# A change to a kernel

A Trainium2 kernel in raw Bass. Each change is traced through the code before it is run; then its result is given, and at the end why.

## The inputs

From the reference program:

~~~python
kernel_name = 'mk_perceiver_d4_seqx_r8_a6d029'
~~~

The reference program's inputs, by name, type and shape:

~~~text
x: float32 [32, 32, 128]
ctx_1024: float32 [32, 257, 128]
fside_Bx16xSxS2_0: float32 [32, 16, 32, 257]
mask_BxS2_bk1: bool [32, 257]
L0_xattn_Wk: float32 [128, 128]
L0_xattn_Wv: float32 [128, 128]
L0_xattn_bv: float32 [128]
L0_xattn_Wq: float32 [128, 128]
L0_xattn_bq: float32 [128]
L0_xattn_Wo: float32 [128, 128]
L0_xattn_bo: float32 [128]
L0_attn_Wq: float32 [128, 128]
L0_attn_Wk: float32 [128, 128]
L0_attn_Wv: float32 [128, 128]
L0_attn_Wg: float32 [128, 128]
L0_attn_Wo: float32 [128, 128]
L0_attn_gamma: float32 [128]
L0_attn_beta: float32 [128]
L0_ffn_Wg: float32 [128, 8]
L0_ffn_Ws1: float32 [128, 256]
L0_ffn_Ws3: float32 [128, 256]
L0_ffn_Ws2: float32 [256, 128]
L0_ffn_We1: float32 [8, 128, 256]
L0_ffn_We3: float32 [8, 128, 256]
L0_ffn_We2: float32 [8, 256, 128]
L1_xattn_Wq: float32 [128, 1024]
L1_xattn_Wkv: float32 [128, 2048]
L1_xattn_Wo: float32 [1024, 128]
L1_xattn_bo: float32 [128]
L1_attn_wq: float32 [128, 128]
L1_attn_wk: float32 [32, 128]
L1_attn_wv: float32 [32, 128]
L1_attn_wo: float32 [128, 128]
L1_ffn_gate_w: float32 [128, 4]
L1_ffn_gate_b: float32 [4]
L1_ffn_dp_w1: float32 [128, 64]
L1_ffn_dp_b1: float32 [64]
L1_ffn_dp_w2: float32 [64, 1]
L1_ffn_dp_b2: float32 [1]
L1_ffn_ew1: float32 [4, 128, 256]
L1_ffn_eb1: float32 [4, 256]
L1_ffn_ew2: float32 [4, 256, 128]
L1_ffn_eb2: float32 [4, 128]
L2_xattn_Wq: float32 [128, 128]
L2_xattn_Wk: float32 [128, 128]
L2_xattn_Wv: float32 [128, 128]
L2_xattn_Wo: float32 [128, 128]
L2_xattn_W1: float32 [512, 128]
L2_xattn_b1: float32 [512]
L2_xattn_W2: float32 [128, 512]
L2_xattn_b2: float32 [128]
L2_xattn_g1: float32 [128]
L2_xattn_be1: float32 [128]
L2_xattn_g2: float32 [128]
L2_xattn_be2: float32 [128]
L2_attn_Wq: float32 [128, 128]
L2_attn_bq: float32 [128]
L2_attn_Wk: float32 [128, 128]
L2_attn_bk: float32 [128]
L2_attn_Wv: float32 [128, 128]
L2_attn_bv: float32 [128]
L2_attn_Wo: float32 [128, 128]
L2_attn_bo: float32 [128]
L2_attn_rel_bias: float32 [32, 16]
L2_attn_W1: float32 [128, 128]
L2_attn_b1: float32 [128]
L2_attn_W2: float32 [128, 128]
L2_attn_b2: float32 [128]
L2_ffn_Wg: float32 [4, 128, 4]
L2_ffn_bg: float32 [4, 4]
L2_ffn_W1: float32 [4, 128, 512]
L2_ffn_b1: float32 [4, 512]
L2_ffn_W2: float32 [4, 512, 128]
L2_ffn_b2: float32 [4, 128]
L3_xattn_Wq: float32 [128, 128]
L3_xattn_bq: float32 [128]
L3_xattn_Wk: float32 [128, 128]
L3_xattn_bk: float32 [128]
L3_xattn_Wv: float32 [128, 128]
L3_xattn_bv: float32 [128]
L3_xattn_Wo: float32 [128, 128]
L3_xattn_bo: float32 [128]
L3_attn_W_qkv: float32 [384, 128]
L3_attn_W_proj: float32 [128, 128]
L3_attn_b_proj: float32 [128]
L3_attn_ln_gamma: float32 [128]
L3_attn_ln_beta: float32 [128]
L3_attn_spatial_centers: float32 [128, 2]
L3_ffn_U1: float32 [128, 32]
L3_ffn_V1: float32 [32, 512]
L3_ffn_b1: float32 [512]
L3_ffn_U2: float32 [512, 32]
L3_ffn_V2: float32 [32, 128]
L3_ffn_b2: float32 [128]
~~~

## The kernel

This version passes the check below. Parts that the changes do not touch are left out, as marked.

~~~python
from contextlib import ExitStack
import concourse.bass as bass
from concourse import mybir
F32 = mybir.dt.float32
I32 = mybir.dt.int32
ALU = mybir.AluOpType
ACT = mybir.ActivationFunctionType
AX = mybir.AxisListType.X
P = 128
B = 32
S = 32
NT = B * S // P
TOK = B * S
KEYS = 257
KPAD = 260
H = 16
HG = 4
DK = 8
FQ = P + 1
DH1 = 64
UNIT = 256
# ... lines 22 to 27 stand in the diff
    groups = {
# ... lines 29 to 66 left out
    def up(self, name, k=1):
        self.n[name] = self.n.get(name, 0) + k
        return self.value(name)
# ... lines 70 to 83 left out
def perceiver(nc, ctxT, ctxN, fside, mask, wpack, wrows, l1x_w, units, relb, x_in, out):
    ctx = ExitStack()
    with ctx:
        def sb(name, shape, dt=F32):
# ... lines 88 to 95 left out
        ZT = sb("ZT", [P, TOK])
        OT = sb("OT", [P, TOK])
        ACC = sb("ACC", [P, NT, P])
        ACCB = sb("ACCB", [P, NT, P])
        CTX = sb("CTX", [P, 2, 2592])
        WB = sb("WB", [P, 2, WCOLS])
# ... lines 102 to 104 left out
        SM = sb("SM", [P, 1456])
# ... lines 106 to 111 stand in the diff
        def w(name):
            a, n = SPANS[name]
            return W[:, a:a + n]
        def row(name):
            return RB[:, ROWS.index(name), :]
        def rows_t(name, nt=NT):
            return row(name).unsqueeze(1).broadcast_to([P, nt, P])
        def flat_rows(name):
            return row(name).unsqueeze(1).broadcast_to([P, NT, P])
        def col(name, n=1):
            a = SPANS["cols"][0] + COLS[name]
            return W[:, a:a + n]
        def ar(a, n):
            return AR[:, a:a + n]
# ... lines 126 to 128 left out
        names = """act_ran dve_ran pool_ran
# ... lines 130 to 147 left out
            ck_ready ck_taken ck_taken_d ck_taken_p cq_ready cq_taken  cv_ready cv_taken c_vb_ready
# ... lines 149 to 155 stand in the diff
        l0_at = lambda s: CTX[:, s % 6, 0:l0_size] if s % 6 < 2 else ar(7172 + l0_size * (s % 6 - 2), l0_size)
# ... lines 157 to 159 left out
        l0_qp = ar(0, TOK)
        l0_qt = ar(TOK, TOK)
        l0_p = [ar(2048 + KEYS * k, KEYS) for k in range(4)]
# ... lines 163 to 199 left out
        x_u = ar(10004, 96).rearrange("p (h n) -> p h n", h=3)
# ... lines 201 to 206 stand in the diff
        c_last = SM[0:32, 924:1052]
# ... lines 208 to 212 left out
        c_q = ar(0, TOK)
# ... lines 214 to 223 left out
        c_rt = ACCB[:, 0:4, :].rearrange("p t n -> p (t n)")
# ... lines 225 to 227 left out
        r_by_bucket = ACCB[:, 0, :].rearrange("p (m k) -> p m k", m=4)
# ... lines 229 to 242 stand in the diff
        tile_of = lambda a: lambda t: a[:, t, :]
# ... lines 244 to 246 left out
        f_pt = ar(3072, TOK)
# ... lines 248 to 264 left out
        def _(sp):
            seen = Tally(sp)
            sp.dma_start(X[:, :, :], x_in).then_inc(sig["x_landed"], 16)
            a, cols = SPANS["group_first"]
            sp.dma_start(W[:, a:a + cols], wpack[:, a:a + cols]).then_inc(sig["w_first"], 16)
            sp.dma_start(c_last, ctxN[:, 2 * P:KEYS, 0:P].rearrange("b j f -> b (j f)"))\
                .then_inc(sig["last_landed"], 16)
            def load_units(layer, trips=1):
                u0, nu = FF_UNITS[layer]
                if seen.n.get("down_ready"):
                    sp.wait_ge(sig["down_ready"], seen.up("down_ready", 0))
                def load(u, q, free):
                    if free:
                        sp.wait_ge(sig["down_ready"], seen.up("down_ready", 2))
# ... lines 279 to 303 left out
            def l0_load(s):
                if s >= 6:
                    sp.wait_ge(sig["l0s_u"], s - 5)
                if s >= L0_TURNED:
                    src = ctxT[4 * s:4 * s + 4, :, :].rearrange("j p k -> p j k")
                    sp.dma_start(l0_cT[s], src).then_inc(sig[f"keys_landed{s - L0_TURNED}"], 16)
                src = ctxN[4 * s:4 * s + 4, 0:2 * P, :].rearrange("j (p c) f -> p j (c f)", c=2)
                sp.dma_start(l0_cn[s].rearrange("p j c f -> p j (c f)"), src)                    .then_inc(sig[f"l0_rows_landed{s % 6}"], 16)
            for s in range(L0X_STEPS):
                l0_load(s)
            sp.wait_ge(sig["w_l0"], 16)
            load_units("l0f")
            def l1_load(b, k, free):
                if free:
                    sp.wait_ge(sig["yu_ready"], seen.up("yu_ready"))
                    sp.wait_ge(sig["yl_ready"], seen.up("yl_ready"))
                d = sig[f"ctx_landed{k}"]
                sp.dma_start(c_T[k], ctxT[bass.ds(b, 1), :, :].rearrange("j p k -> (j p) k")).then_inc(d, 16)
                src = ctxN[bass.ds(b, 1), 0:2 * P, :].rearrange("j (c p) f -> (j p) c f", c=2)
                sp.dma_start(c_N[k], src).then_inc(d, 16)
                src = ctxN[bass.ds(b, 1), 2 * P:KEYS, :].rearrange("j p f -> (j p) f").broadcast_to([P, FQ])
                sp.dma_start(y_last[k], src).then_inc(d, 16)
# ... lines 326 to 328 left out
            sp.wait_ge(sig["l0s_u"], L0X_STEPS)
# ... lines 330 to 333 left out
            def x_load(b, k, free, with_bias):
                if free:
                    sp.wait_ge(sig["xmax"], seen.up("xmax", 2))
                    sp.wait_ge(sig["xs_ready"], seen.up("xs_ready", 2))
                d = sig[f"ctx_landed{k}"]
                sp.dma_start(c_T[k], ctxT[bass.ds(b, 1), :, :].rearrange("j p k -> (j p) k")).then_inc(d, 16)
                if with_bias:
                    src = fside[bass.ds(b, 1), :, :].rearrange("j (g p) k -> (j p) g k", g=HG)
                    sp.dma_start(c_F[k], src).then_inc(d, 16)
# ... lines 343 to 349 left out
            sp.wait_ge(sig["yu_ready"], seen.up("yu_ready", 0))
            x_loads(True)
            load_units("l2x")
            def kv_load(b0, n, name):
                slot = kv_slot(b0)
                dst = CTX[:, :, :].rearrange("p a n -> p (a n)")[:, KPAD * slot:KPAD * (slot + n)]
                sp.dma_start(dst.rearrange("p (j k) -> p j k", j=n), ctxT[b0:b0 + n, :, :].rearrange("j p k -> p j k"))\
                    .then_inc(sig[name], 16)
            sp.wait_ge(sig["xmax"], seen.up("xmax", 0))
# ... lines 359 to 370 stand in the diff
                sp.dma_start(*to_tokens(u)).then_inc(sig["pair_out_landed"], 16)
            load_units("l2f")
            sp.wait_ge(sig["kv_ready"], 48)
            for b in range(LIVE):
                x_load(b, b % 4, b >= 4, False)
            load_units("l3f")
            sp.wait_ge(sig["w_l3"], 16)
            u0, v2 = FF_UNITS["l3f"][0], SPANS["l3f_v2"][0]
            for c in range(4):
                r = slice(32 * c, 32 * c + 32)
                src = units[u0 + c // 2:u0 + c // 2 + 1, 0:32, P * (c % 2):P * (c % 2) + P]
                sp.dma_start(V1R[r, :], src.rearrange("u p n -> (u p) n")).then_inc(sig["rank_landed"], 16)
                if c:
                    sp.dma_start(W[r, v2:v2 + P], wpack[0:32, v2:v2 + P]).then_inc(sig["rank_landed"], 16)
            for a, b, ready, k in ((0, 4, "out_d", 1), (4, 6, "out_a", 1), (6, 8, "out_d", 2)):
                sp.wait_ge(sig[ready], k)
                sp.dma_start(out[:, a:b, :], X[:, a:b, :]).then_inc(sig["out_landed"], 16)
            sp.wait_ge(sig["out_landed"], 48)
        @block.tensor
        def _(pe):
            seen = Tally(pe)
            bank = lambda k: PS[:, k, :]
# ... lines 393 to 402 left out
            def keep_clock(k, times, cols=512):
                for _ in range(times):
                    pe.matmul(PS[:, k, 0:cols], ident, W[:, 0:cols], start=True, stop=True, skip_group_check=True)
            def half_taken(hh):
                name = ("turned_a", "turned_d")[hh]
                pe.wait_ge(sig[name], seen.up(name))
# ... lines 409 to 420 left out
            def project(src, weight, halves=None):
                for t in range(NT):
                    if halves and t % 4 == 0:
                        halves(t // 4)
                    m = pe.matmul(PS[:, 6 + t // 4, 128 * (t % 4):128 * (t % 4) + 128],
                                  src[:, P * t:P * t + P], weight, start=False, stop=True, skip_group_check=True)
                    if t % 4 == 3:
                        m.then_inc(sig["proj_ready"], 1)
# ... lines 429 to 431 left out
                def up(q, hh, first=False):
                    if hh == 0:
                        pe.wait_ge(sig[f"unit_landed{q}"], seen.up(f"unit_landed{q}", 16))
                    for c in range(2):
                        if not first:
                            pe.wait_ge(sig["h_ready"], seen.up("h_ready"))
                        m = pe.matmul(bank(2 * c), WB[:, q, 128 * c:128 * c + 128],
                                      src[:, 512 * hh:512 * hh + 512], start=True, stop=True)
                        if gated:
                            m = pe.matmul(bank(2 * c + 1), WB[:, q, UNIT + 128 * c:UNIT + 128 * c + 128],
                                          src[:, 512 * hh:512 * hh + 512], start=True, stop=True)
                        m.then_inc(sig["up_ready"], 1)
# ... lines 444 to 735 left out
            def taken(*names):
                for name in names:
                    pe.wait_ge(sig[name], seen.up(name))
# ... lines 739 to 747 left out
            def c_scores(half, groups, query, causal=False):
                for tt in range(4):
                    for b in range(4):
                        for g in groups:
                            r = slice(32 * g, 32 * g + 32)
                            n = 16 * half + 4 * tt + b
                            m = pe.matmul(c_out_at(half, b, g)[:, P * tt:P * tt + P], query(n)[r],
                                          c_kb[r, P * n:P * n + P], start=not causal, stop=True,
# ... lines 756 to 762 stand in the diff
                    m = pe.transpose(PS[:, u if to is None else to, P * tt:P * tt + P], c_p[u][:, P * tt:P * tt + P],
# ... lines 764 to 773 left out
            def c_weigh(u):
# ... lines 775 to 786 left out
                if u % 4 == 2:
                    m.then_inc(sig["c_values"], 1)
# ... lines 789 to 809 left out
            def self_attention(q, k, v, o, wrote, causal, bias=None):
# ... lines 811 to 818 left out
                def keys(bank_k, part):
# ... lines 820 to 858 left out
                if bias:
                    pe.wait_ge(sig["bias_ready"], bias)
# ... lines 861 to 872 left out
            def kv_project(b, k):
                pe.matmul(PS[:, k, 0:KEYS], w("l3x_k"), kv_T[kv_slot(b)][:, 0:KEYS], start=True, stop=True)\
                    .then_inc(sig["kv_ready"], 1)
                for c in range(2):
                    m = pe.matmul(PS[:, k + 1, P * c:P * c + P], kv_T[kv_slot(b)][:, P * c:P * c + P], w("l3x_v"),
                                  start=True, stop=True)
                m.then_inc(sig["kv_ready"], 1)
# ... lines 880 to 918 stand in the diff
                c_turn(0)
# ... lines 920 to 960 left out
            def cross(kname, vname, biased, src, bias=None):
# ... lines 962 to 1038 left out
                def x_stored(b):
                    q = b % 2
                    keys = kv_k(b) if b >= LIVE else None
# ... lines 1042 to 1056 left out
                if biased:
                    x_four(first=True)
                    seen.loop(B // 4 - 2, {f"ctx_landed{k}": 32 for k in range(4)} |
                              {"xmax": 8, "xexp": 16, "xsum_spread": 8, "xt_ready": 12} |
                              {k: 4 for k in "xk_taken xv_taken xqb xpt_a xpt_d".split()}, lambda i: x_four())
                    x_four(last=True)
                    x_turn(1, 0, last=True)
                    x_turn(1, 1, last=True)
# ... lines 1065 to 1072 stand in the diff
                    x_turn(1, 1, last=True)
                    x_pv(2, values=kv_v(B - 2))
                    x_pv(3, values=kv_v(B - 1))
                seen.up("xt_ready", 3)
                seen.up("xmax", 2 if biased else 2 * B)
                if bias:
                    pe.wait_ge(sig["bias_ready"], bias)
# ... lines 1080 to 1094 left out
            wide(2, w("l2a_q"), XNT, True).then_inc(sig["lin_ready"], 1)
            wide(4, w("l2a_k"), XNT).then_inc(sig["lin_ready"], 1)
            wide(6, w("l2a_v"), XNT).then_inc(sig["lin_ready"], 1)
            pair_attention()
            pe.wait_ge(sig["c_pt_taken"], 16)
            pe.wait_ge(sig["sum_ready"], 1)
# ... lines 1101 to 1122 stand in the diff
                turn(XN) if r == 0 else turn(ACC, "down_used")
                src = XNT if r == 0 else ZT
                def gates():
                    for t in range(NT):
                        m = pe.matmul(PS[:, 6, 4 * t:4 * t + 4], src[:, P * t:P * t + P],
# ... lines 1128 to 1133 stand in the diff
            pe.wait_ge(sig["w_l3"], 16)
# ... lines 1135 to 1137 left out
            project(OT, w("l3x_o"))
            keep_clock(2, 1)
            self_attention("l3a_q", "l3a_k", 1, "l3a_o", 5, False, 10)
            turn(XN)
            for hh in range(2):
                half_taken(hh)
                pe.matmul(bank(2 + hh), VW[:, 3, :], XNT[:, 512 * hh:512 * hh + 512], start=True, stop=True)\
                    .then_inc(sig["lin_ready"], 1)
# ... lines 1146 to 1156 left out
            pe.wait_ge(sig["rank_landed"], 16 * 7)
# ... lines 1158 to 1197 left out
        def _(act):
            seen = Tally(act)
            def f(o, i, fn=ACT.Identity, **k):
                return act.activation(o, i, fn, **k)
# ... lines 1202 to 1232 left out
            def ff(layer, gates=None, between=None):
                gated, fn, _ = LAYERS_FF[layer]
                nu = FF_UNITS[layer][1]
                def half(q, hh, landed=False):
# ... lines 1237 to 1244 left out
                    for c in range(2):
# ... lines 1246 to 1248 left out
                        f(f_h[hh][:, c, :], PS[:, 2 * c, :], fn,
                                 bias=WB[:, q, 3 * UNIT + c:3 * UNIT + c + 1]).then_inc(sig["h_ready"], 1)
# ... lines 1251 to 1437 left out
            def c_weighed(half):
                act.wait_ge(sig["c_values"], seen.up("c_values"))
                act.copy(c_un[half], PS[:, 4 * half, :]).then_inc(sig["c_un_taken"], 1)
                act.wait_ge(sig["c_un_taken"], seen.up("c_un_taken"))
            def self_attention(scale, second_norm=False):
                norm(carried_tile, XN)
                turned(XNT[:, :])
                if second_norm:
                    act.wait_ge(sig["second_var"], 1)
                    f(second, second, ACT.Sqrt, bias=eps_col).then_inc(sig["second_std"], 1)
# ... lines 1448 to 1451 left out
                for half in range(2):
# ... lines 1453 to 1457 left out
                    f(c_q[:, 512 * half:512 * half + 512], PS[:, 4, :], scale=scale).then_inc(sig["cq_taken"], 1)
# ... lines 1459 to 1462 left out
                for hh, name in enumerate(("x_half_a", "x_half_d")):
                    act.copy(flat(X)[:, 512 * hh:512 * hh + 512], PS[:, 6 + hh, :]).then_inc(sig[name], 1)
# ... lines 1465 to 1493 left out
            def entropy():
                act.wait_ge(sig["gate_entropy"], seen.up("gate_entropy"))
                f(g_z[:, 2, :], g_z[:, 1, :], ACT.Exp, scale=-1.0).then_inc(sig["gate_act"], 1)
                act.wait_ge(sig["gate_act"], seen.up("gate_act"))
# ... lines 1498 to 1506 stand in the diff
                    act.wait_ge(sig["xk_ready"], seen.up("xk_ready"))
                    f(x_k[k % 2], PS[:, 0, 0:KEYS], bias=col(bk) if bk else 0.0).then_inc(sig["xk_taken"], 1)
# ... lines 1509 to 1559 left out
            turned(ZT[:, :], LAYERS_FF["l2x"][1], scale=z_scale, bias=z_shift)
# ... lines 1561 to 1564 left out
            act.wait_ge(sig["lin_ready"], seen.up("lin_ready"))
# ... lines 1566 to 1590 stand in the diff
                name = "ck_taken" if h else "act_ran"
# ... lines 1592 to 1603 left out
            act.wait_ge(sig["c_out"], 4)
# ... lines 1605 to 1619 stand in the diff
                f(g_e[:, 0:32], g_e[:, 0:32], ACT.Exp).then_inc(sig["gate_act"], 1)
                act.wait_ge(sig["gate_act"], seen.up("gate_act"))
                prepare(LAYERS_FF["l2f"][1])
            for r in range(4):
                turned(XNT[:, :] if r == 0 else ZT[:, :], LAYERS_FF["l2f"][1])
# ... lines 1625 to 1631 left out
            act.wait_ge(sig["lin_ready"], seen.up("lin_ready"))
            seen.up("lin_ready")
            act.copy(f_pt[:, 0:512], PS[:, 2, :]).then_inc(sig["lin_taken"], 1)
            act.wait_ge(sig["lin_taken"], seen.up("lin_taken"))
            for hh in range(2):
                for c in range(4):
                    act.wait_ge(sig["up_ready"], seen.up("up_ready"))
                    f(r_h[hh][c], PS[:, r_up[hh][c], :], LAYERS_FF["l3f"][1],
                      bias=WB[:, c // 2, 3 * UNIT + c % 2:3 * UNIT + c % 2 + 1]).then_inc(sig["h_ready"], 1)
                    act.wait_ge(sig["h_ready"], seen.up("h_ready"))
            act.wait_ge(sig["down_ready"], seen.up("down_ready", 2))
            act.copy(ZT[:, 512:768], PS[:, 5, 0:256]).then_inc(sig["turned_a"], 1)
            act.wait_ge(sig["turned_a"], seen.up("turned_a"))
            act.wait_ge(sig["proj_ready"], 2 * 9 + 2)
            act.copy(flat(X)[:, 512:768], PS[:, 7, 0:256]).then_inc(sig["out_a"], 1)
            act.wait_ge(sig["out_a"], 1)
        @block.vector
        def _(dve):
            seen = Tally(dve)
            def tt(o, a, b, op):
                return dve.tensor_tensor(o, a, b, op)
# ... lines 1653 to 1725 left out
                dve.tensor_reduce(g_m, rk, AX, ALU.add).then_inc(sig["dve_ran"], 1)
# ... lines 1727 to 1735 left out
                dve.tensor_reduce(g_m, gl, AX, ALU.max).then_inc(sig["dve_ran"], 1)
# ... lines 1737 to 1739 left out
            def ff(layer, into=ACC, middle=None):
                gated, _, weighed = LAYERS_FF[layer]
                u0, nu = FF_UNITS[layer]
                def hidden(hh):
# ... lines 1744 to 1895 left out
                dve.tensor_scalar(lq[:, t4, :], PS[:, b4, 0:256], 0.0, None, ALU.max).then_inc(sig["dve_ran"], 1)
# ... lines 1897 to 1907 left out
            dve.tensor_reduce(r1, qk.rearrange("p (m d) -> p m d", d=DK), AX, ALU.add).then_inc(sig["dve_ran"], 1)
# ... lines 1909 to 1913 left out
            dve.tensor_reduce(r2, qs.rearrange("p (m d) -> p m d", d=DK), AX, ALU.add).then_inc(sig["dve_ran"], 1)
            dve.wait_ge(sig["dve_ran"], seen.up("dve_ran"))
            dve.tensor_scalar(r2, r2, 1e-6, None, ALU.add).then_inc(sig["dve_ran"], 1)
# ... lines 1917 to 1939 left out
            dve.tensor_copy(g_l, g_e).then_inc(sig["dve_ran"], 1)
            dve.wait_ge(sig["dve_ran"], seen.up("dve_ran"))
            rank_gates(8, w("rank_low8"))
            dve.tensor_scalar(g_rank, g_rank, 2.0, None, ALU.is_lt).then_inc(sig["dve_ran"], 1)
# ... lines 1944 to 1946 left out
                dve.tensor_scalar(f_w[:, :, 0:8], f_w[:, :, 0:8], 1.0 / 3.0, None, ALU.mult).then_inc(sig["dve_ran"], 1)
# ... lines 1948 to 1955 left out
            dve.tensor_scalar(y_hi, MK[:, :, :], 10.0, -5.0, ALU.mult, ALU.add).then_inc(sig["dve_ran"], 1)
# ... lines 1957 to 2015 left out
                dve.tensor_reduce(c_max[u], src, AX, ALU.max).then_inc(sig["dve_ran"], 1)
# ... lines 2017 to 2043 left out
            def c_values(k, halves=(0, 1)):
                for half in halves:
                    dve.wait_ge(sig["cv_ready"], seen.up("cv_ready"))
                    dve.transpose(c_vc[:, 512 * half:512 * half + 512], PS[:, k + half, :]).then_inc(sig["cv_taken"], 1)
                    dve.wait_ge(sig["cv_taken"], seen.up("cv_taken"))
            def attend(pairs=False, then=None):
                if not pairs:
# ... lines 2051 to 2058 left out
                    c_values(2)
                    seen.up("x_half_d")
                    if then:
                        then()
# ... lines 2063 to 2069 stand in the diff
                c_sums(7)
                c_close(1, pairs)
# ... lines 2072 to 2090 left out
            dve.tensor_scalar(z(1), z(0), -1.0, None, ALU.mult).then_inc(sig["dve_ran"], 1)
# ... lines 2092 to 2094 left out
            dve.tensor_scalar(z(0), z(0), 0.0, None, ALU.max).then_inc(sig["dve_ran"], 1)
# ... lines 2096 to 2099 left out
            dve.tensor_scalar(z(0), z(0), 0.5, 1.0 / 1.5, ALU.subtract, ALU.mult).then_inc(sig["dve_ran"], 1)
            dve.wait_ge(sig["dve_ran"], seen.up("dve_ran"))
            dve.tensor_scalar(z(0), z(0), 0.0, 1.0, ALU.max, ALU.min).then_inc(sig["dve_ran"], 1)
            dve.wait_ge(sig["dve_ran"], seen.up("dve_ran"))
            dve.tensor_scalar(z(0), z(0), 3.0, 1.0, ALU.mult, ALU.add).then_inc(sig["dve_ran"], 1)
            dve.wait_ge(sig["dve_ran"], seen.up("dve_ran"))
            dve.tensor_scalar(z(1), z(0), 1.5, 1.0, ALU.is_ge, ALU.add).then_inc(sig["dve_ran"], 1)
            dve.wait_ge(sig["dve_ran"], seen.up("dve_ran"))
            dve.tensor_scalar(z(4), z(0), 2.5, None, ALU.is_gt).then_inc(sig["dve_ran"], 1)
# ... lines 2109 to 2111 left out
            dve.tensor_scalar(z(4), z(0), 3.5, None, ALU.is_ge).then_inc(sig["dve_ran"], 1)
# ... lines 2113 to 2116 left out
            tt(rk, rk, z(1).unsqueeze(2).broadcast_to([P, NT, 4]), ALU.is_lt).then_inc(sig["dve_ran"], 1)
# ... lines 2118 to 2130 left out
            def cross(biased, bv):
                dve.wait_ge(sig["last_ready"], seen.up("last_ready"))
                if biased:
                    dve.tensor_copy(z_scale, PS[:, 7, P:P + 1]).then_inc(sig["dve_ran"], 1)
                    dve.tensor_copy(z_shift, PS[:, 7, 2 * P:2 * P + 1]).then_inc(sig["dve_ran"], 1)
# ... lines 2136 to 2220 left out
                if bv:
                    dve.tensor_scalar(OT[:, :], OT[:, :], col(bv), None, ALU.add).then_inc(sig["x_out"], 1)
# ... lines 2223 to 2232 left out
            tt(flat(ACC), PSF[:, 3072:4096], flat_rows("l2x_b2"), ALU.add).then_inc(sig["acc_ready"], 1)
# ... lines 2234 to 2247 left out
            stats(tile_of(X), range(4, NT))
# ... lines 2249 to 2269 stand in the diff
            seen.up("dve_ran")
            for h in (2, 3):
                name = "ck_taken_d" if h == 3 else "dve_ran"
# ... lines 2273 to 2291 stand in the diff
                if hh == 0:
# ... lines 2293 to 2302 left out
            dve.tensor_copy(flat(ACC), flat(XN)).then_inc(sig["dve_ran"], 1)
# ... lines 2304 to 2314 left out
                dve.tensor_scalar(g_rank[:, 0:32], g_rank[:, 0:32], 2.0, None, ALU.is_lt).then_inc(sig["dve_ran"], 1)
# ... lines 2316 to 2336 left out
                dve.wait_ge(sig["second_root"], 1)
# ... lines 2338 to 2344 stand in the diff
            dve.tensor_copy(ZT[:, 0:512], PS[:, 4, :]).then_inc(sig["down_used"], 1)
# ... lines 2346 to 2349 left out
            dve.tensor_copy(ZT[:, 768:1024], PS[:, 4, 0:256]).then_inc(sig["down_used"], 1)
# ... lines 2351 to 2355 left out
        def _(pool):
# ... lines 2357 to 2364 left out
            def bias(name):
# ... lines 2366 to 2375 left out
            for g in ("l0", "l1", "l2", "l3"):
                a, cols = SPANS["group_" + g]
                if g == "l1":
                    pool.dma_start(RB[:, 1:, :], wrows[:, 1:, :].rearrange("a r n -> (a) r n")
                                   .broadcast_to([P, len(ROWS) - 1, P])).then_inc(sig["rows_landed"], 16)
# ... lines 2381 to 2385 left out
            for j in range(4):
                pool.dma_start(r_raw[32 * j:32 * j + 32], relb.broadcast_to([32, 512])).then_inc(sig["relb_landed"], 16)
# ... lines 2388 to 2539 left out
            bias("l2x_be2")
# ... lines 2541 to 2543 left out
            pool.wait_ge(sig["z_scaled"], 1)
# ... lines 2545 to 2560 stand in the diff
                pool.tensor_scalar(keys[:, :, h], of, w("mask4")[:, h:h + 1], None, ALU.mult)\
                    .then_inc(sig["ck_taken_p" if h == 3 else "pool_ran"], 1)
                if h < 3:
                    seen.up("pool_ran")
            pool.wait_ge(sig["ck_taken_p"], 1)
# ... lines 2566 to 2572 stand in the diff
                    pool.wait_ge(sig["turned"], 2 * 16)
                    pool.tensor_tensor(X[:, :, :], X[:, :, :], ACC[:, :, :], ALU.add).then_inc(sig["sum_ready"], 1)
# ... lines 2575 to 2577 left out
            bias("l3x_bo")
            spread(True)
            normed(16)
            pool.tensor_tensor(x_shift, row("l3a_lnb"), row("l3a_bp"), ALU.add).then_inc(sig["pool_ran"], 1)
# ... lines 2582 to 2600 left out
def kernel(**inputs):
# ... lines 2602 to 2608 left out
    def put(name, m):
        at, n = SPANS[name]
        m = np.asarray(m)
        wp[:m.shape[0], at:at + m.shape[1]] = m
# ... lines 2613 to 2634 left out
    put("l1f_gate", a["L1_ffn_gate_w"])
    put("l1f_dp1", a["L1_ffn_dp_w1"])
    put("l1f_dp2", a["L1_ffn_dp_w2"])
    for c in "qkvo":
        put("l2x_" + c, a["L2_xattn_W" + c].T)
        put("l3x_" + c, a["L3_xattn_W" + c].T)
    by_feature = np.arange(P).reshape(16, 8).T.reshape(-1)
# ... lines 2642 to 2648 stand in the diff
    put("onehot", np.tile(one_hot_buckets().reshape(32, 1024), (4, 1)))
    put("l2f_gate", np.concatenate(list(a["L2_ffn_Wg"]), 1))
    for i, c in enumerate("qkv"):
        put("l3a_" + c, a["L3_attn_W_qkv"][128 * i:128 * i + 128].T)
    put("l3a_o", a["L3_attn_W_proj"].T)
    put("l3f_u1", a["L3_ffn_U1"])
    put("l3f_v2", a["L3_ffn_V2"])
# ... lines 2656 to 2745 left out
~~~

## The check

Each version is built for the chip and then run in the instruction-level simulator with its race detector on. The run must end, and the outputs must be finite and agree with the reference within bounds. A version can fail by a data race, a semaphore race, a deadlock, NaN or inf, wrong values, a read of memory that it has not written, or a refusal by the build. The simulator fills memory that was never written with NaN and refuses most reads of bytes that still belong to an earlier tile.

## Change 1, to the kernel above

~~~diff
--- before.py
+++ after.py
@@ -22,6 +22,7 @@
 WCOLS = 3 * UNIT + 2
 LN_EPS = 1e-5
 LIVE = 8
+KV_EARLY = 8
 KV = 513
 L0X_STEPS = B // 4
 def weight_plan():
@@ -106,6 +107,8 @@
         AR = sb("AR", [P, 24624])
         MK = sb("MK", [P, 3, B], I32)
         VW = sb("VW", [P, 4, P])
+        dram = nc.dram_tensor("pair_dram", (3, P, TOK), F32, kind="Internal").ap()
+        pair_dram = [dram[k] for k in range(3)]
         V1R = sb("V1R", [P, P])
         PS = ctx.enter_context(nc.psum_tensor("PS", [P, 8, 512], F32))
         PSF = PS[:, :, :].rearrange("p b n -> p (b n)")
@@ -149,7 +152,7 @@
             c_scores c_shift c_exp c_rec c_turned c_pt_taken c_values c_un_taken c_spread c_rec_turned c_rec_taken c_select c_out
             second_var second_std second_root
             kv_ready kv_taken kv_taken_a
-            pair_staged pair_staged_d pair_v pair_q pair_landed pair_out_landed pair_pool bias_turned bias_taken_r rank_landed""".split()
+            pair_staged pair_staged_d pair_sent pair_sent_k pair_landed pair_v pair_out_landed pair_out_pool bias_turned rank_landed""".split()
         sig = {n: ctx.enter_context(nc.semaphore(n)) for n in names}
         block = ctx.enter_context(nc.Block())
         l0_size = 4 * KPAD + 8 * FQ
@@ -201,6 +204,11 @@
         x_at = lambda g: 256 * (g % 2) + P * (g // 2)
         x_bank = lambda g: 2 + 2 * (g % 2) + g // 2
         kv_T = [CTX[:, :, :].rearrange("p a n -> p (a n)")[:, KPAD * j:KPAD * j + KPAD] for j in range(19)]
+        kv_order = [20 + n for n in range(12)] + [LIVE + n for n in range(12)]
+        kv_bank = lambda m: 2 * (m % 3) if m < 12 else 2 + 2 * (m % 2)
+        def kv_counts(m):
+            d = 2 * KV_EARLY + (2 * (m + 1) if m < 6 else 12 + min(m - 5, 6))
+            return d, 0 if m < 6 else m - 5 if m < 12 else 6 + 2 * (m - 11)
         kv_slot = lambda b: b - 20 if b >= 20 else b + 4 if b < 15 else b - 15
         kv_k = lambda b: ar(12312 + KV * (b - LIVE), KEYS)
         kv_v = lambda b: ar(12312 + KV * (b - LIVE) + KEYS, 256).rearrange("p (c n) -> p c n", c=2)
@@ -229,14 +237,15 @@
         r_small = ACCB[:, 1, 0:32]
         second = SM[:, 728:736]
         x_shift = Y[:, 0, :]
-        c_v = ar(17408, TOK)
-        c_tokens = ar(2048, 3072)
-        c_pairs = ar(14336, 3072)
-        staged = lambda k: c_tokens.rearrange("p (u k x) -> p k u x", u=H, k=3)[:, k]
-        pair_part = lambda k: c_pairs.rearrange("p (c k m) -> p k m c", c=H, k=3)[:, k]
-        def to_pairs(u):
-            return (c_pairs[DK * u:DK * u + DK, :].rearrange("i (c y) -> i c y", c=H),
-                    c_tokens[:, 192 * u:192 * u + 192])
+        c_wide = ar(1024, P)
+        c_tokens = [ar(a, TOK) for a in (2048, 3072, 6144)]
+        c_pairs = [ar(14336 + TOK * k, TOK) for k in range(3)]
+        pair_part = lambda k: c_pairs[k].rearrange("p (c m) -> p m c", c=H)
+        def sent(k):
+            return (pair_dram[k].rearrange("(u i) (c x) -> (i c) u x", u=H, c=H),
+                    c_tokens[k].rearrange("p (u x) -> p u x", u=H))
+        def to_pairs(k):
+            return c_pairs[k], pair_dram[k]
         def to_tokens(u):
             return ZT[:, 64 * u:64 * u + 64], OT[DK * u:DK * u + DK, :].rearrange("i (c x) -> i c x", c=H)
         flat = lambda a: a[:, :, :].rearrange("p t n -> p (t n)")
@@ -359,12 +368,21 @@
             sp.wait_ge(sig["xs_ready"], seen.up("xs_ready", 0))
             kv_load(20, 12, "keys_landed0")
             kv_load(8, 7, "keys_landed1")
+            sp.wait_ge(sig["pair_staged"], 1)
+            sp.dma_start(*sent(0)).then_inc(sig["pair_sent"], 16)
+            sp.wait_ge(sig["pair_staged_d"], 1)
+            sp.dma_start(*sent(1)).then_inc(sig["pair_sent_k"], 16)
+            sp.wait_ge(sig["pair_sent"], 16)
+            sp.dma_start(*to_pairs(0)).then_inc(sig["pair_landed"], 16)
             sp.wait_ge(sig["pair_staged"], 2)
-            sp.wait_ge(sig["pair_staged_d"], 1)
-            for u in (8, 9, 10, 11, 12, 13):
-                sp.dma_start(*to_pairs(u)).then_inc(sig["pair_landed"], 16)
-            sp.wait_ge(sig["pair_landed"], 16 * 11)
-            sp.wait_ge(sig["kv_ready"], 24)
+            sp.dma_start(*sent(2)).then_inc(sig["pair_sent"], 16)
+            sp.wait_ge(sig["pair_sent_k"], 16)
+            sp.dma_start(*to_pairs(1)).then_inc(sig["pair_landed"], 16)
+            sp.wait_ge(sig["pair_sent"], 32)
+            sp.dma_start(*to_pairs(2)).then_inc(sig["pair_v"], 16)
+            sp.wait_ge(sig["pair_landed"], 32)
+            sp.wait_ge(sig["pair_v"], 16)
+            sp.wait_ge(sig["kv_ready"], 2 * KV_EARLY)
             kv_load(15, 5, "keys_landed2")
             sp.wait_ge(sig["c_out"], seen.up("c_out", 4))
             for u in range(6, 11):
@@ -756,7 +774,8 @@
                                           skip_group_check=True)
                 m.then_inc(sig["c_scores"], len(groups))
             def c_values(k, v, source):
-                pe.matmul(bank(k), VW[:, v, :], source, start=True, stop=True).then_inc(sig["cv_ready"], 1)
+                to = bank(k).rearrange("p (m c) -> p m c", c=H) if len(source.shape) == 3 else bank(k)
+                pe.matmul(to, VW[:, v, :], source, start=True, stop=True).then_inc(sig["cv_ready"], 1)
             def c_turn(u, to=None):
                 pe.wait_ge(sig["c_exp"], seen.up("c_exp"))
                 for tt in range(4):
@@ -880,39 +899,43 @@
             def kv_early():
                 pe.wait_ge(sig["w_l3"], 16)
                 pe.wait_ge(sig["keys_landed0"], 32)
-                for n in range(12):
+                for n in range(KV_EARLY):
                     if n == 0:
                         pe.wait_ge(sig["pair_staged"], 1)
                     elif n == 1:
                         pe.wait_ge(sig["pair_staged_d"], 1)
+                        pe.matmul(PS[:, 1, 0:P], w("l2a_w1"), w("l2a_w2"), start=True, stop=True)
+                        pe.matmul(PS[:, 1, P:2 * P], c_wide, w("l2a_w2"), start=True, stop=True)\
+                            .then_inc(sig["lin_ready"], 1)
                     else:
                         pe.wait_ge(sig["kv_taken"], 2 * n - 2)
-                    kv_project(20 + n, 2 + 2 * (n % 2))
-            def kv_late():
-                pe.wait_ge(sig["keys_landed1"], 32)
-                pe.wait_ge(sig["keys_landed2"], 32)
-                for n in range(12):
-                    if 3 <= n < 9:
-                        pe.wait_ge(sig["kv_taken"], 24 + 2 * (n - 2))
-                    elif n >= 9:
-                        pe.wait_ge(sig["kv_taken"], 36 + n - 8)
-                        pe.wait_ge(sig["kv_taken_a"], n - 8)
-                    kv_project(8 + n, 2 * (n % 3))
+                    kv_project(kv_order[n], 2 + 2 * (n % 2))
+            def kv_late(first, last):
+                if first == 0:
+                    pe.wait_ge(sig["keys_landed1"], 32)
+                for m in range(first, last):
+                    if kv_order[KV_EARLY + m] == 15:
+                        pe.wait_ge(sig["keys_landed2"], 32)
+                    if m >= 3:
+                        d, a = kv_counts(m - 3 if m < 12 else m - 2)
+                        pe.wait_ge(sig["kv_taken"], d)
+                        if a:
+                            pe.wait_ge(sig["kv_taken_a"], a)
+                    kv_project(kv_order[KV_EARLY + m], kv_bank(m))
             def pair_attention():
                 query = lambda n: c_q[:, 32 * n:32 * n + 32]
                 for tt in range(4):
                     m = pe.transpose(PS[:, 0, P * tt:P * tt + P], r_table[:, P * tt:P * tt + P], ident)
                 m.then_inc(sig["bias_turned"], 1)
                 kv_early()
-                pe.wait_ge(sig["pair_v"], 1)
-                c_values(6, 2, c_v[:, 0:512])
-                taken("ck_taken", "ck_taken_d", "bias_taken_r")
-                pe.wait_ge(sig["kv_taken"], 24)
+                taken("ck_taken", "ck_taken_d")
+                pe.wait_ge(sig["kv_taken"], 2 * KV_EARLY)
                 c_scores(0, (0, 1), query)
                 c_scores(0, (2, 3), query)
-                pe.wait_ge(sig["pair_v"], 2)
-                c_values(7, 2, c_v[:, 512:1024])
-                taken("ck_taken", "ck_taken_p", "pair_q")
+                pe.wait_ge(sig["pair_v"], 16)
+                for half in range(2):
+                    c_values(6 + half, 2, pair_part(2)[:, 32 * half:32 * half + 32, :])
+                taken("ck_taken", "ck_taken_p")
                 c_scores(1, (0, 1), query)
                 taken("cv_taken", "cv_taken")
                 c_scores(1, (2, 3), query)
@@ -1065,8 +1088,6 @@
                     x_pv(2)
                     x_pv(3, last=True)
                 else:
-                    pe.wait_ge(sig["kv_taken"], 24 + 18)
-                    pe.wait_ge(sig["kv_taken_a"], 6)
                     for b in range(B):
                         x_stored(b)
                     x_turn(1, 0, last=True)
@@ -1101,22 +1122,19 @@
             carry(ACC)
             out_taken(0)
             out_taken(1)
-            kv_late()
+            kv_late(0, 10)
             pe.wait_ge(sig["pair_out_landed"], 16 * 11)
-            pe.wait_ge(sig["pair_pool"], 16 * (5 + H - 11))
+            pe.wait_ge(sig["pair_out_pool"], 16 * (H - 11))
             project(ZT, w("l2a_o"))
+            kv_late(10, 12)
             turn(Z)
-            for hh in range(2):
-                half_taken(hh)
-                pe.matmul(bank(2 + hh), w("l2a_w1"), ZT[:, 512 * hh:512 * hh + 512], start=True, stop=True)\
-                    .then_inc(sig["lin_ready"], 1)
             pe.wait_ge(sig["acc_ready"], 2)
             carry(ACC)
+            project(ZT, w("l2a_w1"), half_taken)
+            kv_late(12, 16)
             def hidden(hh):
                 name = ("lin_taken", "lin_taken_d")[hh]
                 pe.wait_ge(sig[name], seen.up(name))
-            project(OT, w("l2a_w2"), hidden)
-            keep_clock(4, 6)
             seen.up("norm_act", 4)
             seen.up("norm_ready", 4)
             def moe_round(r):
@@ -1128,6 +1146,8 @@
                                       w("l2f_gate")[:, 4 * r:4 * r + 4], start=True, stop=True)
                     m.then_inc(sig["gate_mm"], 1)
                 ff("l2f", src, gates, close=r == 3)
+            pe.wait_ge(sig["kv_taken"], kv_counts(15)[0])
+            pe.wait_ge(sig["kv_taken_a"], kv_counts(15)[1])
             for r in range(4):
                 moe_round(r)
             keep_clock(2, 2)
@@ -1498,9 +1518,13 @@
                 f(g_z[:, 3, :], g_z[:, 2, :], ACT.Ln, bias=SM[:, 500:501]).then_inc(sig["gate_act"], 1)
                 act.wait_ge(sig["gate_act"], seen.up("gate_act"))
             ff("l1f", between=entropy)
-            def kv_take(n):
-                act.wait_ge(sig["kv_ready"], 24 + 2 * n + 2)
-                act.copy(kv_v(8 + n), PS[:, 2 * (n % 3) + 1, 0:256].rearrange("p (c n) -> p c n", c=2))\
+            def kv_take(m, keys=False):
+                n = KV_EARLY + m
+                if keys:
+                    act.wait_ge(sig["kv_ready"], 2 * n + 1)
+                    f(kv_k(kv_order[n]), PS[:, kv_bank(m), 0:KEYS], bias=col("l3x_bk")).then_inc(sig["kv_taken_a"], 1)
+                act.wait_ge(sig["kv_ready"], 2 * n + 2)
+                act.copy(kv_v(kv_order[n]), PS[:, kv_bank(m) + 1, 0:256].rearrange("p (c n) -> p c n", c=2))\
                     .then_inc(sig["kv_taken_a"], 1)
             def cross(bk):
                 def x_keys(k):
@@ -1566,25 +1590,24 @@
             for k in (0, 2):
                 if k:
                     act.wait_ge(sig["lin_ready"], seen.up("lin_ready", 2))
-                f(staged(k), PSF[:, TOK + TOK * k:2 * TOK + TOK * k].rearrange("p (u x) -> p u x", u=H),
-                  bias=col("l2a_b" + "qkv"[k])).then_inc(sig["pair_staged"], 1)
+                f(c_tokens[k], PSF[:, TOK + TOK * k:2 * TOK + TOK * k], bias=col("l2a_b" + "qkv"[k]))\
+                    .then_inc(sig["pair_staged"], 1)
                 act.wait_ge(sig["pair_staged"], seen.up("pair_staged"))
-            act.wait_ge(sig["pair_staged_d"], 1)
-            for u in (0, 1, 2, 3, 4):
-                act.dma_start(*to_pairs(u)).then_inc(sig["pair_landed"], 16)
             act.wait_ge(sig["bias_turned"], 1)
-            act.copy(c_rt, PS[:, 0, :]).then_inc(sig["bias_taken_r"], 1)
-            act.wait_ge(sig["bias_taken_r"], 1)
-            act.wait_ge(sig["pair_landed"], 16 * 11)
-            act.wait_ge(sig["pair_pool"], 16 * 5)
+            act.copy(c_rt, PS[:, 0, :]).then_inc(sig["act_ran"], 1)
+            act.wait_ge(sig["act_ran"], seen.up("act_ran"))
+            act.wait_ge(sig["lin_ready"], seen.up("lin_ready"))
+            act.copy(w("l2a_w1"), PS[:, 1, 0:P]).then_inc(sig["act_ran"], 1)
+            act.wait_ge(sig["act_ran"], seen.up("act_ran"))
+            act.wait_ge(sig["pair_landed"], 32)
             dst = c_kb[:, 0:2048].rearrange("p (n h m c) -> p h n m c", n=16, h=4, m=2)
             of = pair_part(1)[:, 0:32, :].rearrange("p (n m) c -> p n m c", m=2)
             for h in (0, 1):
                 name = "ck_taken" if h else "act_ran"
                 f(dst[:, h], of, scale=w("mask4")[:, h:h + 1]).then_inc(sig[name], 1)
                 act.wait_ge(sig[name], seen.up(name))
-            act.copy(c_q[:, 512:1024].rearrange("p (m c) -> p m c", c=H), pair_part(0)[:, 32:64, :])                .then_inc(sig["pair_q"], 1)
-            act.wait_ge(sig["pair_q"], 1)
+            act.copy(c_q[:, 512:1024].rearrange("p (m c) -> p m c", c=H), pair_part(0)[:, 32:64, :])                .then_inc(sig["act_ran"], 1)
+            act.wait_ge(sig["act_ran"], seen.up("act_ran"))
             dst = c_kb[:, 2048:4096].rearrange("p (n h m c) -> p h n m c", n=16, h=4, m=2)
             of = pair_part(1)[:, 32:64, :].rearrange("p (n m) c -> p n m c", m=2)
             for h in (0, 1):
@@ -1605,15 +1628,15 @@
             for u in range(0, 6):
                 act.dma_start(*to_tokens(u)).then_inc(sig["pair_out_landed"], 16)
             prepare(ACT.Sqrt)
-            for n in range(6, 12):
-                kv_take(n)
+            for m in range(6, 10):
+                kv_take(m)
             norm(carried_tile, Z, 0.0)
+            for m in range(10, 12):
+                kv_take(m)
             turned(ZT[:, :])
-            act.wait_ge(sig["lin_ready"], seen.up("lin_ready"))
-            seen.up("lin_ready")
-            f(OT[:, 0:512], PS[:, 2, :], bias=col("l2a_b1")).then_inc(sig["lin_taken"], 1)
-            act.wait_ge(sig["lin_taken"], seen.up("lin_taken"))
             norm(carried_tile, Y, 0.0)
+            for m in range(12, 16):
+                kv_take(m, True)
             norm(tile_of(X), XN)
             def gate_exp():
                 act.wait_ge(sig["gate_shift"], seen.up("gate_shift"))
@@ -2063,7 +2086,7 @@
                 for u in range(8):
                     c_shift(u)
                     if pairs and u == 0:
-                        c_values(6, (1,))
+                        c_values(6)
                     if u:
                         c_sums(u - 1)
                 c_close(0, pairs)
@@ -2249,21 +2272,26 @@
             moments(1)
             second_tiles(tile_of(X), XN)
             turned(XNT[:, :])
+            dve.tensor_copy(c_wide, col("l2a_b1").broadcast_to([P, P])).then_inc(sig["dve_ran"], 1)
+            dve.wait_ge(sig["dve_ran"], seen.up("dve_ran"))
             dve.wait_ge(sig["lin_ready"], 6 + 2)
-            dve.tensor_scalar(staged(1), PSF[:, 2048:3072].rearrange("p (u x) -> p u x", u=H), col("l2a_bk"), None,
-                              ALU.add).then_inc(sig["pair_staged_d"], 1)
+            dve.tensor_scalar(c_tokens[1], PSF[:, 2048:3072], col("l2a_bk"), None, ALU.add)\
+                .then_inc(sig["pair_staged_d"], 1)
             dve.wait_ge(sig["pair_staged_d"], 1)
-            def kv_take(b, n, k, values=True):
+            def kv_take(n, k, values=True):
+                b = kv_order[n]
                 dve.wait_ge(sig["kv_ready"], 2 * n + 1)
                 dve.tensor_scalar(kv_k(b), PS[:, k, 0:KEYS], col("l3x_bk"), None, ALU.add).then_inc(sig["kv_taken"], 1)
                 if values:
                     dve.wait_ge(sig["kv_ready"], 2 * n + 2)
                     dve.tensor_copy(kv_v(b), PS[:, k + 1, 0:256].rearrange("p (c n) -> p c n", c=2))\
                         .then_inc(sig["kv_taken"], 1)
-            for n in range(12):
-                kv_take(20 + n, n, 2 + 2 * (n % 2))
-            dve.wait_ge(sig["pair_landed"], 16 * 11)
-            dve.wait_ge(sig["pair_pool"], 16 * 5)
+            for n in range(KV_EARLY):
+                kv_take(n, 2 + 2 * (n % 2))
+            dve.wait_ge(sig["lin_ready"], 6 + 4)
+            tt(row("l2a_b2"), row("l2a_b2"), PS[:, 1, P:2 * P], ALU.add).then_inc(sig["dve_ran"], 1)
+            seen.up("dve_ran")
+            dve.wait_ge(sig["pair_landed"], 32)
             dst = c_kb[:, 0:2048].rearrange("p (n h m c) -> p h n m c", n=16, h=4, m=2)
             of = pair_part(1)[:, 0:32, :].rearrange("p (n m) c -> p n m c", m=2)
             dve.tensor_copy(c_q[:, 0:512].rearrange("p (m c) -> p m c", c=H), pair_part(0)[:, 0:32, :])                .then_inc(sig["dve_ran"], 1)
@@ -2273,19 +2301,16 @@
                 dve.tensor_scalar(dst[:, h], of, w("mask4")[:, h:h + 1], None, ALU.mult)\
                     .then_inc(sig[name], 1)
                 dve.wait_ge(sig[name], seen.up(name))
-            c_values(6, (0,))
             attend(True)
-            for n in range(12):
-                kv_take(8 + n, 12 + n, 2 * (n % 3), n < 6)
+            for m in range(10):
+                kv_take(KV_EARLY + m, kv_bank(m), m < 6)
             layernorm(carried_tile, Z, True)
+            for m in range(10, 12):
+                kv_take(KV_EARLY + m, kv_bank(m), False)
             turned(ZT[:, :])
             dve.wait_ge(sig["norm_act"], 4 * 12)
             tt(ACC[:, :, :], Z[:, :, :], rows_t("l2a_b2"), ALU.add).then_inc(sig["acc_ready"], 1)
             dve.wait_ge(sig["acc_ready"], seen.up("acc_ready"))
-            dve.wait_ge(sig["lin_ready"], 6 + 3 + 2)
-            dve.tensor_scalar(OT[:, 512:1024], PS[:, 3, :], col("l2a_b1"), None, ALU.add)\
-                .then_inc(sig["lin_taken_d"], 1)
-            dve.wait_ge(sig["lin_taken_d"], seen.up("lin_taken_d"))
             layernorm(carried_tile, Y, True)
             for hh in range(2):
                 s = slice(512 * hh, 512 * hh + 512)
@@ -2338,7 +2363,7 @@
             attend(then=second_root)
             layernorm(carried_tile, XN, True)
             turned(XNT[:, :], True)
-            dve.wait_ge(sig["lin_ready"], 6 + 3 + 2 + 2)
+            dve.wait_ge(sig["lin_ready"], 6 + 4 + 2)
             dve.tensor_copy(f_pt[:, 512:1024], PS[:, 3, :]).then_inc(sig["lin_taken_d"], 1)
             dve.wait_ge(sig["lin_taken_d"], seen.up("lin_taken_d"))
             dve.wait_ge(sig["down_ready"], seen.up("down_ready"))
@@ -2545,16 +2570,7 @@
             normed(11)
             pool.tensor_tensor(ACC[:, :, :], XN[:, :, :], rows_t("l2a_bo"), ALU.add).then_inc(sig["sum_ready"], 1)
             pool.wait_ge(sig["sum_ready"], 1)
-            pool.wait_ge(sig["pair_staged"], 2)
-            pool.wait_ge(sig["pair_staged_d"], 1)
-            for u in (6, 7, 5, 14, 15):
-                pool.dma_start(*to_pairs(u)).then_inc(sig["pair_pool"], 16)
-            pool.wait_ge(sig["pair_landed"], 16 * 11)
-            pool.wait_ge(sig["pair_pool"], 16 * 5)
-            for half in range(2):
-                pool.tensor_copy(c_v[:, 512 * half:512 * half + 512].rearrange("p (m c) -> p m c", c=H),
-                                 pair_part(2)[:, 32 * half:32 * half + 32, :]).then_inc(sig["pair_v"], 1)
-            pool.wait_ge(sig["pair_v"], 2)
+            pool.wait_ge(sig["pair_landed"], 32)
             keys = c_kb[:, 2048:4096].rearrange("p (n h m c) -> p n h m c", n=16, h=4, m=2)
             of = pair_part(1)[:, 32:64, :].rearrange("p (n m) c -> p n m c", m=2)
             for h in (2, 3):
@@ -2566,7 +2582,7 @@
             spread_values()
             pool.wait_ge(sig["c_out"], seen.up("c_out", 2))
             for u in range(11, H):
-                pool.dma_start(*to_tokens(u)).then_inc(sig["pair_pool"], 16)
+                pool.dma_start(*to_tokens(u)).then_inc(sig["pair_out_pool"], 16)
             normed(14)
             for r in range(4):
                 if r == 3:
@@ -2642,7 +2658,7 @@
     for c in "qkv":
         put("l2a_" + c, a["L2_attn_W" + c].T[:, by_feature])
     put("l2a_o", a["L2_attn_Wo"].T[by_feature])
-    put("l2a_w1", a["L2_attn_W1"].T)
+    put("l2a_w1", a["L2_attn_W1"])
     put("l2a_w2", a["L2_attn_W2"].T)
     put("head_mask", (p[:, None] // 32 == (p[None, :] % 32) // 8).astype(f))
     put("fold", (p[:, None] % 32 == np.arange(32)[None, :]).astype(f))
~~~

### Trace

1. Hunks in order.
- `KV_EARLY = 8`; new DRAM `pair_dram` (3,128,1024); semaphores `pair_sent`, `pair_sent_k`, `pair_out_pool` replace `pair_q`, `pair_pool`, `bias_taken_r`.
- `kv_order`, `kv_bank`, `kv_counts`; `c_wide` at AR 1024; `c_tokens` at 2048, 3072, 6144; `c_pairs` at 14336.
- SP: the token-to-pair shuffle goes through DRAM.
- PE: `c_values` takes a 3-D source; 8 early key/value projections; W1·W2 product into bank 1; `kv_late` in three parts; the L2 two-matmul stage becomes one `project`.
- PE: cross waits move ahead of the MoE.
- ACT and DVE: matching takes, `lin_ready` counts, `c_values(6)`.
- Pool: DMAs and V copies removed.
- Host: `l2a_w1` untransposed.

2. Layout. Old `to_pairs(u)` mapped source partition i*16+c to `c_pairs[8u+i, c*192+y]`. New `sent(k)` writes DRAM row 8u+i, column 64c+x, from token partition (i c), column 64u+x. Strides 1024 for i (8) and 64 for c (16) merge into a 128-count step of 64, so both sides are [128,16,64]. `"p (c m) -> p m c"` then reads the same element as the old view. The layout agrees.

3. Does a DRAM read start before its write lands? `sent(0)` raises `pair_sent` to 16, waited before `to_pairs(0)`. `sent(2)` is issued only after that wait, so 16 can be met only by `sent(0)`; 32 guards `to_pairs(2)`. `sent(1)` has `pair_sent_k`. `pair_landed` has two DMAs in flight, but every consumer waits for 32. The Trainium skill's DMA page makes only the full count evidence of landing; each wait here uses it.

4. Are tokens overwritten while being sent? ACT, DVE and Pool start writing `c_kb` after `pair_landed >= 32`, which implies `sent(0)` and `sent(1)` finished. `sent(2)` reads AR 6144..7168 and is closed by `pair_sent` 32 or `pair_v`. The offsets of `c_kb`, `c_p` and `c_vc` are in left-out lines. V-derived buffers follow `pair_v`; a `c_p` at 6144 would have no wait on `pair_sent` 32 or `pair_v` before the first `c_shift`. This rests on an unseen line and stays open without evidence of an overlap.

5. Folded weights. `matmul(PS[:,1,0:P], w1, w2)` gives W1ᵀW2ᵀ, since `l2a_w1` now holds W1. `c_wide` repeats b1 along the free axis, so the second product has b1·W2ᵀ in every row. The old stage was Identity plus bias, hence linear; Z·W1ᵀW2ᵀ + b1W2ᵀ + b2 is the same value. DVE writes `c_wide` and waits before `pair_staged_d`, which PE waits on at n=1. ACT writes back `l2a_w1` after `lin_ready`, waits `act_ran`, and later raises `ck_taken`, which PE consumes. The one-row add completes before `ck_taken_d`, because h=2 waits the accumulated `dve_ran`.

6. `lin_ready`: q, k, v make 7, 8, 9 and the fold 10. ACT tallies 7, 9, 10; DVE uses 8 and `6 + 4`. The L3 pair makes 11 and 12: ACT waits 11 and DVE `6 + 4 + 2`. The two old increments and their `up` lines are gone together.

7. Bank 1: ACT reads columns 0..127 and DVE columns 128..255, both after `lin_ready` 10, with no semaphore between them. Can they collide? The Trainium skill's PSUM page counts two engines' reads of one bank and quadrant in the same cycle as a collision. ACT reads right after the copy from bank 0. DVE first completes eight `kv_take`s, 16 operations paced by PE, of which only the first pair precedes the event ACT waits for besides `lin_ready`. The reads are thus far apart in time, though not ordered by a wait. No bytes are written by either, so there is no data race on values. This remains the doubtful access. The next PE write into bank 1, in `c_scores(0, ...)`, follows `ck_taken` and `ck_taken_d`, which close both reads.

8. Early takes: n=0 uses banks 2,3 after Q was staged; n=1 uses 4,5 after K was staged; n=7 waits `kv_taken` 12, meaning n=5 is done in the same bank. Scores wait for 16. The half-1 query copy by ACT, formerly `pair_q`, is waited on `act_ran` before the second `ck_taken`. `c_rt` is covered the same way.

9. `c_values`: source [128,32,16], and bank 6 or 7 viewed [128,32,16], 512 fp32 each. `pair_v` 16 implies V was staged out of banks 6 and 7. DVE takes both halves after `c_shift(0)`; PE reaches both products without needing anything later from DVE, so there is no cycle. PE's two `cv_taken` waits match two increments.

10. Late takes, by hand. DVE takes two each for m=0..5 (12), then one each for m=6..11 (6): total 16+18=34. ACT takes one each for 6..11 (6), then two each for 12..15: 14. m=3 waits counts(0)=18. m=9 waits counts(6)=(29,1). m=12, banks 2,3, waits counts(10)=(33,5); m=10 was their last user. m=13 waits counts(11) for bank 4. m=14 waits counts(12)=(34,8), and ACT has 6+2 after m=12. The final wait is (34,14). All match.

11. Is there a deadlock around the splits? PE runs m=0..9, then the output projection; ACT and DVE take through m=9 before the Z norm. PE issues 10 and 11 before `turn(Z)`; ACT and DVE take them after that norm and before `turned`. PE issues 12..15 after the second projection; ACT takes them after norm Y, which needs only that projection. m=12 needs DVE's m=10, taken before `turned`. Every wait looks backwards.

12. Key slots: b=15 is index 19, m=11, and that trip waits `keys_landed2`. Its load overwrites slots 0..4 after `kv_ready` 16, when n=0..7 have read them. b=28..31 use slots 8..11, untouched. AR ends at 12312+24·513=24624, the allocation.

13. `project(ZT, w1, half_taken)` consumes the turned tallies after `carry`, and keeps two `proj_ready` increments, so `2 * 9 + 2` stands. `lin_taken` tallies use `up` at printed uses. `pair_out_landed` is 6+5=11 and `pair_out_pool` 5, as waited. The internal DRAM tensor and DMA shapes show no illegal operand.

14. Weighing: counts, banks and algebra close. The riskiest new access is the unordered pair of reads of bank 1, separated by the eight DVE takes and closed against PE by `ck_taken` and `ck_taken_d`; the unseen AR neighbour of 6144 comes next. Neither is a demonstrated failure, so a pass is the likelier forecast, with B the main alternative.

Verdict before the run: it passes the check (chance of passing: 68 in 100).

### Result

The version failed with a data race.

~~~text
PsumBankConflict: PSUM bank conflict (core 0): DVE READ(PS) and the earlier Activation READ(PS) both use PSUM bank 1, partitions 0-31, and nothing orders them: the earlier instruction is Activation instruction #542 and engine DVE is only synchronized with Activation instructions through #539.
Prior Instruction I-6707 : ACT TensorCopy wait:S[lin_ready]>=10 out=[dt.float32@W_set+3505:[[6081, 128], [1, 128]]] in=[dt.float32@PS_set+512:[[4096, 128], [1, 128]]]  update:S[act_ran]++1
Current Instruction I-9333 : DVE TensorTensor wait:S[lin_ready]>=10 out=[dt.float32@RB_set+1792:[[3200, 128], [1, 128]]] in=[dt.float32@RB_set+1792:[[3200, 128], [1, 128]], dt.float32@PS_set+640:[[4096, 128], [1, 128]]] op=AluOpType.add  update:S[dve_ran]++1
~~~

## Trying a fix

Step 7 names this pair: I-6707, ACT's copy of columns 0 to 127, and I-9333, DVE's add from column 128, both wait only for `lin_ready` 10. Distance in time is no order. Giving both reads to DVE supplies one without another semaphore; ACT keeps its `lin_ready` wait.

~~~diff
--- before.py
+++ after.py
@@ -1598,6 +1598,4 @@
             act.wait_ge(sig["act_ran"], seen.up("act_ran"))
             act.wait_ge(sig["lin_ready"], seen.up("lin_ready"))
-            act.copy(w("l2a_w1"), PS[:, 1, 0:P]).then_inc(sig["act_ran"], 1)
-            act.wait_ge(sig["act_ran"], seen.up("act_ran"))
             act.wait_ge(sig["pair_landed"], 32)
             dst = c_kb[:, 0:2048].rearrange("p (n h m c) -> p h n m c", n=16, h=4, m=2)
@@ -2290,4 +2288,6 @@
                 kv_take(n, 2 + 2 * (n % 2))
             dve.wait_ge(sig["lin_ready"], 6 + 4)
+            dve.tensor_copy(w("l2a_w1"), PS[:, 1, 0:P]).then_inc(sig["dve_ran"], 1)
+            dve.wait_ge(sig["dve_ran"], seen.up("dve_ran"))
             tt(row("l2a_b2"), row("l2a_b2"), PS[:, 1, P:2 * P], ALU.add).then_inc(sig["dve_ran"], 1)
             seen.up("dve_ran")
~~~

Bank 1 now has a single reader for the folded product. The copy is waited on `dve_ran` before `ck_taken_d`, which PE takes before `c_scores` and before the projection with `l2a_w1`. One increment and one tally leave `act_ran`, and one of each joins `dve_ran`; the `lin_ready` counts stay. The risk left is a later fault that the first hid, such as the banks of `turn` beside the late takes or an overlap at AR 6144, both in left-out lines. Chance of passing: 77 in 100.

The patched version passed the check.

The run confirms that one reader closes the fault; the patched version was not run on a chip. It cures. The new `dve_ran` wait between copy and add is more order than the fault needs, since neither uses the other's result, and the run does not prove it or ACT's kept `lin_ready` wait necessary. Given up is ACT's share: the copy now follows DVE's eight early takes. The forecast's banks of `turn` and AR 6144 rested on left-out lines.

## Why change 1 failed

The rule that decides is in the message and in the Trainium skill's PSUM page: two engines may not use one bank and quadrant at once, even for two reads of disjoint columns. Before the change the folded products did not exist, so these two readers were not there.

On a chip an overlap would raise `PSUM_COLLISION` and could return wrong reads. DVE first finishes its eight early takes, so an overlap is unlikely, but no wait excludes it (not run).

The trace in hindsight. Step 7 found the exact pair and dismissed it: "The reads are thus far apart in time, though not ordered by a wait. No bytes are written by either, so there is no data race on values." It took distance in time for order and race-free values for a pass. The check looks for a path of increments and waits, and its data race includes a PSUM bank conflict. Step 7 had itself cited the skill page that counts reads against reads. The printed lines showed the gap: after its read ACT raises `act_ran`, then `act_ran` again for h = 0, and no printed DVE line waits on it; the `ck_taken` that follows goes to PE.

Step 14 repeated the error: "closed against PE by `ck_taken` and `ck_taken_d`" orders PE after both readers, not the readers with each other. Step 7 also misplaces the takes: besides `lin_ready`, ACT waits for `bias_turned`, which PE raises before `kv_early()` starts, so no take precedes that event.

The counts in steps 6, 10 and 12 recount correctly. The doubt of step 4 about AR 6144 stands on lines that the patched version leaves unchanged, and the check reported nothing there.

To carry over. When a change lets two engines use one PSUM bank in the same quadrant, even only to read different columns, look for a chain of increments and waits that orders one access after the other. A shared wait on the producer, or a long run of other work in between, is not such an order.
